# Output bank seeded with the residual by the scalar engine instead of by identity matmuls

A Trainium2 kernel in raw Bass, reviewed for correctness before it was run.

## The reference

~~~python
import numpy as np
import jax
import jax.numpy as jnp
def _softmax(x, axis=-1):
    return jax.nn.softmax(x, axis=axis)
def _gelu(x):
    return jax.nn.gelu(x, approximate=True)
def _silu(x):
    return jax.nn.silu(x)
def _sigmoid(x):
    return jax.nn.sigmoid(x)
def _layernorm(x, axis=-1, eps=1e-05):
    m = jnp.mean(x, axis=axis, keepdims=True)
    v = jnp.var(x, axis=axis, keepdims=True)
    return (x - m) / jnp.sqrt(v + eps)
def _scatter_add(tgt, idx, src, axis=0):
    return tgt.at[idx].add(src)
def _segment_sum(src, seg, n):
    return jax.ops.segment_sum(src, seg, n)
kernel_name = 'mk_prb_d1_jaxref_r8_e799ad'
def setup_inputs(seed: int=0):
    np.random.seed(seed)
    _w = jnp.asarray
    def _L0_attn_setup():
        import jax, jax.numpy as jnp
        import numpy as np
        B, L, D = (4, 512, 128)
        PHAZOR_SCALE_START = 32.0
        PHAZOR_SCALE_END = 2048.0
        key = jax.random.key(seed)
        ks = jax.random.split(key, 7)
        x = jax.random.normal(ks[0], (B, L, D), dtype=jnp.float32)
        phazor_init_re = jax.random.normal(ks[1], (D,), dtype=jnp.float32)
        phazor_init_im = jax.random.normal(ks[2], (D,), dtype=jnp.float32)
        phazor_angle = jax.random.normal(ks[3], (D,), dtype=jnp.float32)
        ln_minus_ln_phazor_abs = jax.random.normal(ks[4], (D,), dtype=jnp.float32)
        last_conv_re = jax.random.normal(ks[5], (D,), dtype=jnp.float32)
        last_conv_im = jax.random.normal(ks[6], (D,), dtype=jnp.float32)
        ln_phazor_scale = jnp.exp(jnp.linspace(np.log(1.0 / PHAZOR_SCALE_START), np.log(1.0 / PHAZOR_SCALE_END), D)).astype(jnp.float32)
        return {'x': x, 'phazor_init_re': phazor_init_re, 'phazor_init_im': phazor_init_im, 'phazor_angle': phazor_angle, 'ln_minus_ln_phazor_abs': ln_minus_ln_phazor_abs, 'last_conv_re': last_conv_re, 'last_conv_im': last_conv_im, 'ln_phazor_scale': ln_phazor_scale}
    _L0_attn_in = _L0_attn_setup()
    def _L0_ffn_setup():
        import jax, jax.numpy as jnp
        import numpy as np
        BLOCK = 16
        _GRID = jnp.array([0.0, 0.5, 1.0, 1.5, 2.0, 3.0, 4.0, 6.0], dtype=jnp.float32)
        _MID = jnp.array([0.25, 0.75, 1.25, 1.75, 2.5, 3.5, 5.0], dtype=jnp.float32)
        def fp4_quant_dequant(x):
            shape = x.shape
            xb = x.reshape(shape[:-1] + (shape[-1] // BLOCK, BLOCK))
            scale = jnp.max(jnp.abs(xb), axis=-1, keepdims=True) / 6.0
            scale = jnp.maximum(scale, jnp.float32(1e-12))
            xn = xb / scale
            idx = jnp.searchsorted(_MID, jnp.abs(xn))
            q = _GRID[idx] * jnp.sign(xn) * scale
            return q.reshape(shape)
        def fp4_linear(x, w):
            xq = fp4_quant_dequant(x)
            wq = fp4_quant_dequant(w)
            return jnp.einsum('bsk,nk->bsn', xq, wq)
        key = jax.random.key(seed)
        k1, k2, k3, k4 = jax.random.split(key, 4)
        H, I = (128, 352)
        x = jax.random.normal(k1, (4, 512, H), dtype=jnp.float32)
        w_gate = jax.random.normal(k2, (I, H), dtype=jnp.float32) * 0.02
        w_up = jax.random.normal(k3, (I, H), dtype=jnp.float32) * 0.02
        w_down = jax.random.normal(k4, (H, I), dtype=jnp.float32) * 0.02
        return {'x': x, 'w_gate': w_gate, 'w_up': w_up, 'w_down': w_down}
    _L0_ffn_in = _L0_ffn_setup()
    _d = {'L0_attn_x': _L0_attn_in['x'], 'L0_attn_phazor_init_re': _L0_attn_in['phazor_init_re'], 'L0_attn_phazor_init_im': _L0_attn_in['phazor_init_im'], 'L0_attn_phazor_angle': _L0_attn_in['phazor_angle'], 'L0_attn_ln_minus_ln_phazor_abs': _L0_attn_in['ln_minus_ln_phazor_abs'], 'L0_attn_last_conv_re': _L0_attn_in['last_conv_re'], 'L0_attn_last_conv_im': _L0_attn_in['last_conv_im'], 'L0_attn_ln_phazor_scale': _L0_attn_in['ln_phazor_scale'], 'L0_ffn_w_gate': _L0_ffn_in['w_gate'], 'L0_ffn_w_up': _L0_ffn_in['w_up'], 'L0_ffn_w_down': _L0_ffn_in['w_down']}
    _x0 = _d['L0_attn_x']
    _d['L0_attn_x'] = jax.random.normal(jax.random.fold_in(jax.random.key(seed), 1), (4, 1024, 128), dtype=_x0.dtype)
    del _x0
    return _d
def reference(L0_attn_x, L0_attn_phazor_init_re, L0_attn_phazor_init_im, L0_attn_phazor_angle, L0_attn_ln_minus_ln_phazor_abs, L0_attn_last_conv_re, L0_attn_last_conv_im, L0_attn_ln_phazor_scale, L0_ffn_w_gate, L0_ffn_w_up, L0_ffn_w_down):
    def _L0_attn_ref(x, phazor_init_re, phazor_init_im, phazor_angle, ln_minus_ln_phazor_abs, last_conv_re, last_conv_im, ln_phazor_scale):
        import jax, jax.numpy as jnp
        import numpy as np
        B, L, D = (4, 512, 128)
        PHAZOR_SCALE_START = 32.0
        PHAZOR_SCALE_END = 2048.0
        b, length, d = x.shape
        dtype = x.dtype
        xc = x.astype(jnp.complex64)
        decay = jnp.exp(ln_minus_ln_phazor_abs)
        phazor = jnp.exp((phazor_angle * 1j - decay) * ln_phazor_scale)
        t = jnp.arange(length, dtype=jnp.float32)[:, None]
        phazor_progression = phazor[None, :] ** t
        phazor_init = phazor_init_re + 1j * phazor_init_im
        filt = phazor_progression * phazor_init[None, :]
        filter_fft = jnp.fft.fft(filt, n=2 * length, axis=0)
        x_fft = jnp.fft.fft(xc, n=2 * length, axis=1)
        conv_filter_x = jnp.fft.ifft(filter_fft[None] * x_fft, axis=1)[:, :length]
        last_conv = (last_conv_re + 1j * last_conv_im)[None, None, :]
        conv_with_past = conv_filter_x + last_conv * phazor_progression[None] * phazor[None, None, :]
        gate = 1.0 - jnp.exp(-decay * ln_phazor_scale)
        y = conv_with_past * gate
        return y.real.astype(dtype)
    def _L0_ffn_ref(x, w_gate, w_up, w_down):
        import jax, jax.numpy as jnp
        import numpy as np
        BLOCK = 16
        _GRID = jnp.array([0.0, 0.5, 1.0, 1.5, 2.0, 3.0, 4.0, 6.0], dtype=jnp.float32)
        _MID = jnp.array([0.25, 0.75, 1.25, 1.75, 2.5, 3.5, 5.0], dtype=jnp.float32)
        def fp4_quant_dequant(x):
            shape = x.shape
            xb = x.reshape(shape[:-1] + (shape[-1] // BLOCK, BLOCK))
            scale = jnp.max(jnp.abs(xb), axis=-1, keepdims=True) / 6.0
            scale = jnp.maximum(scale, jnp.float32(1e-12))
            xn = xb / scale
            idx = jnp.searchsorted(_MID, jnp.abs(xn))
            q = _GRID[idx] * jnp.sign(xn) * scale
            return q.reshape(shape)
        def fp4_linear(x, w):
            xq = fp4_quant_dequant(x)
            wq = fp4_quant_dequant(w)
            return jnp.einsum('bsk,nk->bsn', xq, wq)
        gate = fp4_linear(x, w_gate)
        y = fp4_linear(x, w_up)
        h = jax.nn.silu(gate) * y
        return fp4_linear(h, w_down)
    x = L0_attn_x
    xn = _layernorm(x, axis=-1)
    x = x + _L0_attn_ref(xn, L0_attn_phazor_init_re, L0_attn_phazor_init_im, L0_attn_phazor_angle, L0_attn_ln_minus_ln_phazor_abs, L0_attn_last_conv_re, L0_attn_last_conv_im, L0_attn_ln_phazor_scale) + _L0_ffn_ref(xn, L0_ffn_w_gate, L0_ffn_w_up, L0_ffn_w_down)
    return x
_drawn_inputs = setup_inputs
def setup_inputs(seed=0):
    import zlib
    import numpy as np
    out = dict(_drawn_inputs(seed))
    spreads = {}
    factors = {'L0_attn_last_conv_re': 53.045,
     'L0_attn_last_conv_im': 64.0,
     'L0_ffn_w_gate': 5.634,
     'L0_ffn_w_up': 5.477,
     'L0_ffn_w_down': 5.499,
     'L0_attn_phazor_init_im': 6.199,
     'L0_attn_phazor_angle': 5.148}
    for name, (base, spread) in spreads.items():
        noise = np.random.default_rng([zlib.crc32(name.encode()), seed]).standard_normal(out[name].shape)
        drawn = base * np.exp(spread * noise) if base else spread * noise
        out[name] = jnp.asarray(drawn.astype(out[name].dtype))
    for name, factor in factors.items():
        out[name] = (out[name] * factor).astype(out[name].dtype)
    return out
~~~

## The kernel before

This version passed the check below.

Parts that the change does not touch are left out, as marked.

~~~python
import math
import concourse.bass as bass
from concourse import mybir
from contextlib import ExitStack
def build(nc, x_in, params_in, w_in, out):
    F32, BF16, I32 = mybir.dt.float32, mybir.dt.bfloat16, mybir.dt.int32
    ALU = mybir.AluOpType
    ACT = mybir.ActivationFunctionType
    X_AXIS = mybir.AxisListType.X
    B, L, D = x_in.shape
    P = 128
    I = w_in.shape[1] - 6 * P
    NCH = 3
    ROWS = [min(P, I - P * c) for c in range(NCH)]
    CUT = [min(P * c, I - P) for c in range(NCH)]
    TWICE = P * (NCH - 1) - CUT[-1]
    BLK = 16
    TG = 4
    PAIR = 2
    GT = TG * P
    HALVES = L // GT
    NG = B * HALVES
    NT = B * L // P
    NP = NT // PAIR
    XB = D // BLK
    HB = I // BLK
    WB = w_in.shape[1] // BLK
    HBP = PAIR * HB
    XBG = TG * XB
    GU = 2 * NCH * P
    FIRST = 4
    TINY = 1e-12
    NUDGE = 1.0 + 2.0 ** -22
    K = 2.0 ** 22
    FLOOR = 1.5 * K
    BEND = 2.0 ** 23 / 12
    BASE = 2.0 ** 24 / 3
    ROUND = 1.5 * 2.0 ** 23
    x_tiles = x_in.rearrange("b (h p j) d -> (b h) p j d", j=TG, p=P)
    out_tiles = out.rearrange("b (h p j) d -> (b h) p j d", j=TG, p=P)
    ctx = ExitStack()
    with ctx:
        def sb(name, shape, dt=F32):
            return ctx.enter_context(nc.sbuf_tensor(name, shape, dt))
        def ps(name, shape):
            return ctx.enter_context(nc.psum_tensor(name, shape, F32))
        def sem(name):
            return ctx.enter_context(nc.semaphore(name))
        x_all = sb("x_all", [P, NT, D])
        par = sb("par", [P, 7])
        w_raw = sb("w_raw", [P, WB * BLK])
        w_q = sb("w_q", [P, WB * BLK])
        w_v = sb("w_v", [P, GU])
        w_sq = sb("w_sq", [P, GU], BF16)
        w_big = sb("w_big", [P, GU], BF16)
        w_amax = sb("w_amax", [P, WB])
        w_scale = sb("w_scale", [P, WB])
        w_inv = sb("w_inv", [P, WB])
        wg_T = sb("wg_T", [P, I])
        wu_T = sb("wu_T", [P, I])
        wd_T = sb("wd_T", [P, NCH, D])
        ident = sb("ident", [P, P])
        plus = sb("plus", [P, P], BF16)
        minus = sb("minus", [P, P], BF16)
        consts = sb("consts", [P, 11])
        above = sb("above", [P, HBP + XBG])
        steps = sb("steps", [P, GT + 1], I32)
        turns = sb("turns", [P, GT + 1])
        whole = sb("whole", [P, GT + 1])
        fold = sb("fold", [P, GT + 1])
        diag = [sb(f"diag{k}", [P, P]) for k in range(3)]
        cos_t = sb("cos_t", [P, GT + 1])
        sin_t = sb("sin_t", [P, GT + 1])
        in_tab = sb("in_tab", [P, 2, GT])
        out_tab = sb("out_tab", [P, 2, GT])
        turned = sb("turned", [P, B, 4])
        vec = sb("vec", [P, 24])
        expo = sb("expo", [P, 1], I32)
        bn = sb("bn", [P, NT, 6])
        apart = sb("apart", [P, NT])
        within = sb("within", [P, NT])
        rstd = sb("rstd", [P, NT])
        shift = sb("shift", [P, NT])
        xn = [sb(f"xn{k}", [P, GT]) for k in range(3)]
        xv = [sb(f"xv{k}", [P, GT]) for k in range(3)]
        xsq = sb("xsq", [P, GT])
        xbig = [sb(f"xbig{k}", [P, GT], BF16) for k in range(2)]
        xt = [sb(f"xt{k}", [P, GT]) for k in range(2)]
        xn_T = [sb(f"xn_T{k}", [P, GT]) for k in range(2)]
        xq_T = [sb(f"xq_T{k}", [P, GT]) for k in range(2)]
        u = [sb(f"u{k}", [P, 2, GT]) for k in range(2)]
# ... lines 92 to 105 left out
        hq = [sb(f"hq{k}", [P, PAIR, I]) for k in range(3)]
        hq_T = [sb(f"hq_T{k}", [P, NCH * P]) for k in range(3)]
        ps_u = ps("ps_u", [P, 2 * PAIR, 512])
        ps_g = ps("ps_g", [P, 512])
        ps_x = ps("ps_x", [P, 512])
        ps_h = ps("ps_h", [P, 512])
        ps_o = ps("ps_o", [P, 512])
        s_par = sem("par_loaded")
        s_w = sem("w_loaded")
        s_x = [sem(f"x_loaded{g}") for g in range(NG)]
        s_const = sem("const_columns")
        s_idz = sem("ident_zeroed")
# ... lines 118 to 151 left out
        s_wT = sem("w_transposed")
        s_wTc = sem("w_T_copied")
        s_wcut = sem("w_overlap_cleared")
        s_bn = sem("moments_ready")
# ... lines 156 to 167 left out
        s_xnT = sem("xn_transposed")
        s_xnTc = sem("xn_T_copied")
        s_xqT = sem("xq_transposed")
        s_xqTc = sem("xq_T_copied")
        s_u = sem("u_halves_ready")
        s_scan = [sem(f"scans_done_{n}") for n in ("re", "im")]
        s_y = sem("y_halves_ready")
        s_gate = sem("gate_done")
        s_up = sem("up_done")
        s_silu = sem("silu_done")
        s_h = sem("h_done")
        s_ham = sem("h_amax_ready")
        s_above = sem("h_scales_above_tiny")
        s_den = sem("h_scales_ready")
        s_own = sem("scales_by_vector")
        s_rc = sem("h_inverses_ready")
        s_hv = sem("hv_ready")
        s_big = sem("big_ready")
        s_ht = sem("ht_ready")
        s_hn = sem("hn_ready")
        s_hnp = sem("hn_by_gpsimd")
        s_hsq = sem("h_squared")
        s_hq = sem("hq_ready")
        s_hqe = sem("last_hq_ready")
        s_hT = sem("h_transposed")
        s_hTc = sem("h_T_copied")
        s_down = sem("out_tile_summed")
        s_oc = sem("out_copied")
        s_store = sem("stored")
        block = ctx.enter_context(nc.Block())
        (V_CR, V_CI, V_ANG, V_LND, V_LASTR, V_LASTI, V_SC) = range(7)
        def blocks(ap):
            return ap.rearrange("p (b e) -> p b e", e=BLK)
        def spread(ap):
            return ap.unsqueeze(2).to_broadcast([ap.shape[0], ap.shape[1], BLK])
        def flat(t):
            return t.rearrange("p j n -> p (j n)")
        def col(n):
            return vec[:, n:n + 1]
        def p(n):
            return par[:, n:n + 1]
        theta, decay, gate, neg_gate = col(2), col(10), col(11), col(12)
        first_re, first_im, neg_turn = col(18), col(19), col(20)
        base_c, quarter_c, round_c, unround_c, tiny_c, neg_tiny_c = (consts[:, n:n + 1] for n in range(6))
        def factor_c(n):
            return consts[:, 5 + n:6 + n]
        X_COLS = slice(HBP, HBP + XBG)
        def in_tiles(t):
            return t.rearrange("d (p j) -> d j p", j=TG)
        def slot(q):
            return ps_u[:, q % 2 * PAIR:(q % 2 + 1) * PAIR, :]
        def in_slot(q, j0=0, j1=PAIR):
            return slot(q)[:, j0:j1, 0:I]
# ... lines 221 to 237 left out
        def with_x(q):
            return q % 2 == 1 and FIRST <= (q + 5) // 2 < NG
        def hq_blocks(q, j0=0, j1=PAIR):
            return hq[q % 3][:, j0:j1, :].rearrange("p j (b e) -> p j b e", e=BLK)
        def hn_blocks(q, j0=0, j1=PAIR):
            return hn[q % 3][:, j0:j1, :].rearrange("p j (b e) -> p j b e", e=BLK)
        def w_bank(n):
            return ps_u[:, n, 0:NCH * D]
        def w_cols(n):
            return slice(n * NCH * D, (n + 1) * NCH * D)
        LAST = NP - 1
        CLEFT = 17
        OWN = (0, 1, 2, 3, LAST)
# ... lines 251 to 254 left out
        SETTLED = 4
        U_ONCE = (2, 3, 4, 5, 6, 7)
        Y_ONCE = (1, 2, 3, 4, 5, 6)
# ... lines 258 to 261 left out
        BACK = (12, 13, 14,)
        def n_back(q):
            return sum(1 for k in BACK if k <= q)
        def hn_count(q, n=None):
            return done(q, n) - n_back(q)
        def x_part(g, n):
            return ((0, GT // 2), (GT // 2, GT))[n] if g == 0 else (0, GT)
        def x_done(g, n=1):
            return g + 1 + n
        @block.sync
        def _(sp):
            for g in range(NG):
                if g == HALVES:
                    sp.dma_start(w_raw[:, :], w_in[:, :]).then_inc(s_w, 16)
                sp.dma_start(x_all[:, g * TG:(g + 1) * TG, :], x_tiles[g]).then_inc(s_x[g], 16)
            for g in range(NG - 1):
                sp.wait_ge(s_oc, g + 1)
                sp.dma_start(out_tiles[g], x_all[:, g * TG:(g + 1) * TG, :]).then_inc(s_store, 16)
            for n, (j0, j1) in enumerate(((0, 2), (2, 3), (3, 4))):
                sp.wait_ge(s_oc, NG + n + 1)
                sp.dma_start(out_tiles[NG - 1][:, j0:j1, :],
                             x_all[:, (NG - 1) * TG + j0:(NG - 1) * TG + j1, :]).then_inc(s_store, 16)
            sp.wait_ge(s_store, 16 * (NG + 2))
        @block.gpsimd
        def _(pool):
            pool.iota(steps[:, :], pattern=[[1, GT + 1]], base=0, channel_multiplier=0).then_inc(s_iota, 1)
            pool.memset(ident[:, :], 0.0).then_inc(s_idz, 1)
            for c, value in ((base_c, BASE), (quarter_c, math.pi / 2), (round_c, ROUND), (unround_c, -ROUND),
                             (tiny_c, TINY * NUDGE), (neg_tiny_c, -TINY * NUDGE)):
                pool.memset(c, value).then_inc(s_const, 1)
            for n in range(1, 6):
                pool.memset(factor_c(n), 1.0 / math.factorial(n)).then_inc(s_const, 1)
            pool.wait_ge(s_idz, 1)
            pool.affine_select(out=ident[:, :], in_=ident[:, :], compare_op=ALU.not_equal, fill=1.0,
                               base=0, pattern=[[-1, P]], channel_multiplier=1).then_inc(s_ident, 1)
            pool.wait_ge(s_theta, 2)
            pool.wait_ge(s_iota, 1)
            pool.tensor_scalar(turns[:, :], steps[:, :], theta, 0.0, ALU.mult, ALU.add).then_inc(s_turns, 1)
            n_v = [0]
            def v_step(ins):
                n_v[0] += 1
                ins.then_inc(s_vec, 1)
                pool.wait_ge(s_vec, n_v[0])
            LN2_HI = 0.693145751953125
            LN2_LO = math.log(2.0) - LN2_HI
            def decay_rates():
                pool.wait_ge(s_dexp, 1)
                v_step(pool.tensor_tensor(col(3), col(0), p(V_SC), ALU.mult))
                v_step(pool.tensor_scalar(col(4), col(3), 87.0, -87.0, ALU.min, ALU.max))
                v_step(pool.tensor_scalar(col(5), col(4), 1.0 / math.log(2.0), ROUND, ALU.mult, ALU.add))
                v_step(pool.tensor_scalar(col(6), col(5), 1.0, -ROUND, ALU.mult, ALU.add))
                v_step(pool.tensor_scalar(col(7), col(6), LN2_HI, None, ALU.mult))
                v_step(pool.tensor_tensor(col(7), col(7), col(4), ALU.subtract))
                v_step(pool.tensor_scalar(col(8), col(6), LN2_LO, col(7), ALU.mult, ALU.add))
# ... lines 316 to 419 left out
            def cut_down():
                pool.wait_ge(s_wTc, 3)
                pool.memset(wd_T[0:TWICE, NCH - 1, :], 0.0).then_inc(s_wcut, 1)
            decay_rates()
            part_turns()
# ... lines 425 to 459 left out
            for q in range(SETTLED, NP):
                g = q // 2
                if q % 2 == 0:
                    if g - 1 in Y_ONCE:
                        modulate_both(g - 1)
                    else:
                        modulate(g - 1, 0)
                        modulate(g - 1, 1)
                    if g + 2 < NG:
                        divide_x(g + 2)
                    if g not in U_ONCE:
# ... lines 471 to 474 left out
                else:
                    if g + 2 < NG:
                        shift_x(g + 2)
                        shift_back_x(g + 2)
# ... lines 479 to 483 left out
                    scale_h(q - 1)
                    if g + 2 < NG:
                        scale_x(g + 2)
                    if g + 1 < NG:
                        if g + 1 in U_ONCE:
                            demodulate_both(g + 1)
# ... lines 490 to 494 left out
        def _(act):
# ... lines 496 to 499 left out
            TURN = 2 * math.pi * (1 - 2.0 ** -22)
# ... lines 501 to 523 left out
            def diagonal(n):
                act.wait_ge(s_ident, 1)
                act.mul(diag[n][:, :], ident[:, :], (p(V_CR), p(V_CI))[n]).then_inc(s_diag, 1)
            def neg_diagonal():
                act.wait_ge(s_diag, 1)
                act.mul(diag[2][:, :], diag[0][:, :], -1.0).then_inc(s_diag, 1)
            def copy_in_table(n):
                act.wait_ge(s_tab, n + 1)
                act.copy(in_tab[:, n, :], ps_o[:, :]).then_inc(s_intab, 1)
            def out_table_re():
                act.wait_ge(s_decay, 1)
# ... lines 535 to 556 left out
            def decay_column(q, j):
# ... lines 558 to 562 left out
                else:
                    act.wait_ge(s_wT, 1)
                act.copy(slot(q)[:, j, 511:512], decay).then_inc(s_dcol, 1)
            def signed_ident(n):
                act.wait_ge(s_ident, 1)
                act.mul((plus, minus)[n][:, :], ident[:, :], (1.0, -1.0)[n]).then_inc(s_signs, 1)
            def square_w(n):
                act.wait_ge(s_wv, n + 1)
# ... lines 571 to 575 left out
            def copy_weight(n):
                src, dst = ((ps_u[:, 3, :], wg_T[:, :]), (ps_h, wu_T[:, :]), (ps_o, flat(wd_T[:, :, :])))[n]
                act.wait_ge(s_wT, n + 1)
                act.copy(dst, src[:, 0:dst.shape[1]]).then_inc(s_wTc, 1)
            def square_down():
                act.wait_ge(s_dv, 1)
# ... lines 582 to 585 left out
            def normalise(t):
                g, j = t // TG, t % TG
                act.wait_ge(s_stats, 1 if t < 2 * TG else 2)
                if g >= 3 and j == 0:
                    act.wait_ge(s_xv, x_done(g - 3))
                    act.wait_ge(s_xnT, g - 2)
                    act.wait_ge(s_xam, g - 2)
                act.activation(xn[g % 3][:, j * D:(j + 1) * D], x_all[:, t, :], ACT.Identity,
                               scale=rstd[:, t:t + 1], bias=shift[:, t:t + 1]).then_inc(s_xn, 1)
            def square_x(g, n=1):
# ... lines 596 to 607 left out
            def copy_xnT(g):
                act.wait_ge(s_xnT, g + 1)
                if g >= 2:
                    act.wait_ge(s_u, 2 * (g - 1))
                act.copy(in_tiles(xn_T[g % 2][:, :]), ps_x[:, :].rearrange("d (j p) -> d j p", j=TG)).then_inc(s_xnTc, 1)
            def copy_xqT(g, n=1):
                c0, c1 = x_part(g, n)
                act.wait_ge(s_xqT, x_done(g, n))
                if g >= 2:
                    act.wait_ge(s_up, TG * (g - 1))
                act.copy(xq_T[g % 2][:, c0:c1], ps_x[:, c0:c1]).then_inc(s_xqTc, 1)
            def silu_tile(t):
                q, j = t // PAIR, t % PAIR
                act.wait_ge(s_gate, t + 1)
                if q >= 2 and j == 0:
                    act.wait_ge(s_h, q - 1)
                act.activation(silu[q % 2][:, j, :], ps_g[:, 0:I], ACT.Silu).then_inc(s_silu, 1)
            def copy_hT(t):
                act.wait_ge(s_hT, t + 1)
                if t >= 3:
                    act.wait_ge(s_down, t - 2)
                act.copy(hq_T[t % 3][:, :], h_bank(t)[:, 0:NCH * P]).then_inc(s_hTc, 1)
            def square_h(q):
                act.wait_ge(s_hv, done(q))
# ... lines 632 to 640 left out
                        act.wait_ge(s_hn, hn_count(q - 2))
                if q in BACK:
                    act.wait_ge(s_hsq, n_back(q))
                    act.activation(big[q % 2][:, :, :], hsq[:, :, :], ACT.Identity, bias=base_c).then_inc(s_big, 1)
                    return
                act.wait_ge(s_hv, done(q, n))
                act.activation(big[q % 2][:, j0:j1, :], in_slot(q, j0, j1), ACT.Abs, scale=K).then_inc(s_big, 1)
            def scales_above(q):
                n = HBP + (XBG if with_x(q) else 0)
                act.wait_ge(s_ham, q + 1)
                if with_x(q):
                    act.wait_ge(s_xam, (q + 5) // 2 + 1)
                if n_late(q) > 1:
                    act.wait_ge(s_den, n_late(q) - 1)
                act.activation(above[:, 0:n], maxima(q)[:, 0:n], ACT.Relu, scale=NUDGE / 6,
                               bias=neg_tiny_c).then_inc(s_above, 1)
            def scales(q):
                n = HBP + (XBG if with_x(q) else 0)
                act.wait_ge(s_above, n_late(q))
                act.wait_ge(s_hq, q - 3)
                if with_x(q):
                    act.wait_ge(s_xq, x_done((q + 5) // 2 - 2))
                act.activation(den[q % 4][:, 0:n], above[:, 0:n], ACT.Identity, bias=tiny_c).then_inc(s_den, 1)
            def copy_tile_out(t, bank):
                act.wait_ge(s_down, t + 1)
                act.copy(x_all[:, t, :], bank[:, 0:D]).then_inc(s_oc, 1)
            def copy_out(g):
                act.wait_ge(s_down, TG * (g + 1))
                act.copy(flat(x_all[:, g * TG:(g + 1) * TG, :]), ps_o[:, :]).then_inc(s_oc, 1)
            signed_ident(0)
            signed_ident(1)
            turns_up()
            whole_turns()
            horner(5)
            horner(4)
            horner(3)
            horner(2)
            horner(1)
            horner(0)
            diagonal(0)
            diagonal(1)
            neg_diagonal()
            normalise(0)
            normalise(1)
            normalise(2)
            normalise(3)
            sine()
            fold_turns()
            cosine()
            normalise(4)
            normalise(5)
            square_w(0)
            big_w(0)
# ... lines 694 to 736 left out
            big_x(2)
            copy_weight(2)
            silu_tile(6)
            copy_hT(0)
            silu_tile(7)
            copy_hT(1)
            turn_im(0)
            turn_re(0)
            copy_xqT(2)
            big_h(2)
            normalise(16)
            normalise(17)
            normalise(18)
            normalise(19)
            silu_tile(8)
            copy_hT(2)
            square_x(3)
            big_x(3)
            silu_tile(9)
            copy_hT(3)
            copy_xnT(2)
            normalise(20)
            normalise(21)
            big_h(3)
            normalise(22)
            normalise(23)
            for q in range(SETTLED, NP):
                g = q // 2
                if q < LAST:
                    silu_tile(2 * q + 2)
                copy_hT(2 * q - 4)
                if q % 2 == 0:
                    copy_out(g - 2)
                    if g % HALVES:
                        turn_im(g // HALVES)
                        turn_re(g // HALVES)
                    silu_tile(2 * q + 3)
                    copy_hT(2 * q - 3)
                    scales_above(q)
                    scales(q)
                    if g + 1 < NG:
                        copy_xqT(g + 1)
                    if g + 2 < NG:
                        square_x(g + 2)
                        big_x(g + 2)
                else:
                    if g + 4 < NG:
                        normalise((g + 4) * TG)
                        normalise((g + 4) * TG + 1)
                    if q < LAST:
                        silu_tile(2 * q + 3)
                    copy_hT(2 * q - 3)
                    if g + 4 < NG:
                        normalise((g + 4) * TG + 2)
                    if q < LAST:
                        scales_above(q)
                        scales(q)
                    if g + 1 < NG:
                        copy_xnT(g + 1)
                    if g + 4 < NG:
                        normalise((g + 4) * TG + 3)
                    if q == LAST:
                        copy_out(NG - 2)
                        copy_hT(NT - 4)
                if q in BACK:
                    square_h(q)
                if q < LAST:
                    big_h(q)
            big_h(LAST, 0)
            big_h(LAST, 1)
            copy_hT(NT - 3)
            copy_tile_out(NT - 4, ps_o)
            copy_tile_out(NT - 3, slot(LAST - 1)[:, 0, :])
            copy_hT(NT - 2)
            copy_hT(NT - 1)
            copy_tile_out(NT - 2, ps_x)
            copy_tile_out(NT - 1, ps_g)
        @block.tensor
        def _(pe):
            pe.wait_ge(s_ident, 1)
            def warm(bank, n):
                for _n in range(n):
                    pe.transpose(bank[:, 0:P], ident[:, :], ident[:, :])
            def place_w(n):
                pe.wait_ge(s_wv, n + 1)
                pe.matmul(w_bank(n), ident[:, :], w_v[:, w_cols(n)], start=True, stop=False)
            def round_w(n):
                pe.wait_ge(s_signs, 2)
                pe.wait_ge(s_wbig, n + 1)
                pe.matmul(w_bank(n), plus[:, :], w_big[:, w_cols(n)], start=False, stop=False)
                pe.matmul(w_bank(n), minus[:, :], w_big[:, w_cols(n)], start=False, stop=True).then_inc(s_wr, 1)
            def place_down():
                pe.wait_ge(s_dv, 1)
                pe.wait_ge(s_intab, 2)
                pe.matmul(ps_o[:, 0:I], ident[:, :], wd_v[:, :], start=True, stop=False)
            def round_down():
                pe.wait_ge(s_dbig, 1)
                pe.matmul(ps_o[:, 0:I], plus[:, :], wd_big[:, :], start=False, stop=False)
                pe.matmul(ps_o[:, 0:I], minus[:, :], wd_big[:, :], start=False, stop=True).then_inc(s_dr, 1)
            def turn_weight(n):
                if n < 2:
                    pe.wait_ge(s_wq, n + 1)
                else:
                    pe.wait_ge(s_dq, 1)
                for c in range(NCH):
                    if n < 2:
                        dst = (ps_u[:, 3, :], ps_h)[n]
                        w = w_q[0:ROWS[c], (n * NCH + c) * D:(n * NCH + c + 1) * D]
                        m = pe.transpose(dst[:, c * P:c * P + ROWS[c]], w, ident[0:ROWS[c], 0:ROWS[c]])
                    else:
                        w = w_q[:, 2 * NCH * D + CUT[c]:2 * NCH * D + CUT[c] + P]
                        m = pe.transpose(ps_o[:, c * P:(c + 1) * P], w, ident[:, :])
                m.then_inc(s_wT, 1)
            def turn_xn(g):
                pe.wait_ge(s_xn, TG * (g + 1))
                pe.wait_ge(s_xqTc, x_done(g))
                for j in range(TG):
                    m = pe.transpose(ps_x[:, j * P:(j + 1) * P], xn[g % 3][:, j * D:(j + 1) * D], ident[:, :])
                m.then_inc(s_xnT, 1)
            def turn_xq(g, n=1):
# ... lines 857 to 860 left out
                for c in range(c0, c1, P):
                    m = pe.transpose(ps_x[:, c:c + P], xv[g % 3][:, c:c + P], ident[:, :])
                m.then_inc(s_xqT, 1)
            def x_cols(t):
# ... lines 865 to 870 left out
            def gate_tile(t):
                if t == 0:
                    pe.wait_ge(s_wTc, 1)
                wait_for_xq(t)
                if t > 0:
                    pe.wait_ge(s_silu, t)
                pe.matmul(ps_g[:, 0:I], x_cols(t), wg_T[:, :], start=True, stop=True).then_inc(s_gate, 1)
            def up_tile(t):
                q, j = t // PAIR, t % PAIR
                if t == 0:
                    pe.wait_ge(s_wTc, 2)
                wait_for_xq(t)
                if t < 2 * PAIR:
                    pe.wait_ge(s_dcol, t + 1)
                if q >= 2 and j == 0:
                    if q - 2 in BACK:
                        pe.wait_ge(s_ht, done(q - 2))
                    else:
                        pe.wait_ge(s_hn, hn_count(q - 2))
                pe.matmul(slot(q)[:, j, 0:I], x_cols(t), wu_T[:, :], start=True, stop=True).then_inc(s_up, 1)
            def in_table(n):
                (d0, d1) = ((diag[0], diag[1]), (diag[1], diag[2]))[n]
                if n == 0:
                    pe.wait_ge(s_diag, 3)
                    pe.wait_ge(s_sin, 1)
                    pe.wait_ge(s_cos, 1)
                else:
                    pe.wait_ge(s_intab, 1)
                pe.matmul(ps_o[:, :], d0[:, :], cos_t[:, 0:GT], start=True, stop=False)
                pe.matmul(ps_o[:, :], d1[:, :], sin_t[:, 0:GT], start=False, stop=True).then_inc(s_tab, 1)
            def turn_h(t):
                q, j = t // PAIR, t % PAIR
                if t == 0:
                    pe.wait_ge(s_stats, 2)
                if t == NT - 1:
                    pe.wait_ge(s_hqe, 1)
                    pe.wait_ge(s_hq, NP + 1)
                elif j == 0:
                    pe.wait_ge(s_hq, q + 1)
                if 0 < t < NT - 1:
                    pe.wait_ge(s_hTc, t)
                for c in range(NCH):
                    m = pe.transpose(h_bank(t)[:, c * P:(c + 1) * P], hq[q % 3][:, j, CUT[c]:CUT[c] + P], ident[:, :])
                m.then_inc(s_hT, 1)
            def place(t):
                if t < NT - 3:
                    return ps_o[:, t % TG * P:(t % TG + 1) * P]
                return (slot(LAST - 1)[:, 0, 0:D], ps_x[:, 0:D], ps_g[:, 0:D])[t - (NT - 3)]
            def sum_parts(t):
                g, j = t // TG, t % TG
                if t == 0:
                    pe.wait_ge(s_wTc, 3)
                if j == 0:
                    pe.wait_ge(s_y, 2 * (g + 1))
                    if t > 0:
                        pe.wait_ge(s_oc, g)
                if t == NT - 3:
                    pe.wait_ge(s_y, 2 * NG)
                    pe.wait_ge(s_ht, LAST)
                if t == NT - 2:
                    pe.wait_ge(s_y, 2 * NG)
                    pe.wait_ge(s_xnTc, NG)
                if t == NT - 1:
                    pe.wait_ge(s_y, 2 * NG)
                    pe.wait_ge(s_silu, NT)
                o = place(t)
                pe.matmul(o, ident[:, :], x_all[:, t, :], start=True, stop=False)
                pe.matmul(o, in_tiles(y[g % 3][:, 0, :])[:, j, :], ident[:, :], start=False, stop=False,
                          is_transpose=True)
                pe.matmul(o, in_tiles(y[g % 3][:, 1, :])[:, j, :], ident[:, :], start=False, stop=False,
                          is_transpose=True)
            def sum_down(t):
                pe.wait_ge(s_hTc, t + 1)
                if t == 0:
                    pe.wait_ge(s_wcut, 1)
                for c in range(NCH):
                    m = pe.matmul(place(t), hq_T[t % 3][:, c * P:(c + 1) * P], wd_T[:, c, :],
                                  start=False, stop=(c == NCH - 1))
                m.then_inc(s_down, 1)
            warm(ps_o, 16)
            place_w(0)
            place_w(1)
            in_table(0)
            round_w(0)
            round_w(1)
            turn_weight(0)
            turn_xq(0, 0)
            turn_weight(1)
            gate_tile(0)
            up_tile(0)
            gate_tile(1)
            turn_xq(0, 1)
            up_tile(1)
            gate_tile(2)
            in_table(1)
            turn_xn(0)
            for q in range(NP):
                a, b = 2 * q - 4, 2 * q - 3
                if q < LAST:
                    gate_tile(2 * q + 3)
                else:
                    sum_parts(NT - 2)
                    sum_parts(NT - 1)
                if q >= 2:
                    turn_h(b)
                if q >= 4 and q % 2 == 0 and q // 2 + 1 < NG:
                    turn_xq(q // 2 + 1)
                if q < LAST:
                    up_tile(2 * q + 2)
                    up_tile(2 * q + 3)
                if q in (0, 2):
                    turn_xq(q // 2 + 1)
                if q + 1 < LAST and (q < SETTLED or q % 2 == 1):
                    gate_tile(2 * q + 4)
                if q >= 2:
                    sum_parts(a)
                    sum_down(a)
                    sum_parts(b)
                    sum_down(b)
                if q % 2 == 0 and q // 2 + 1 < NG:
                    turn_xn(q // 2 + 1)
                if q >= SETTLED and q % 2 == 0 and q + 1 < LAST:
                    gate_tile(2 * q + 4)
                if q >= 1:
                    turn_h(2 * q - 2)
                if q == 0:
                    place_down()
                    round_down()
                if q == 1:
                    turn_weight(2)
            sum_parts(NT - 4)
            turn_h(NT - 3)
            sum_parts(NT - 3)
            sum_down(NT - 4)
            sum_down(NT - 3)
            turn_h(NT - 2)
            turn_h(NT - 1)
            sum_down(NT - 2)
            sum_down(NT - 1)
        @block.vector
        def _(dve):
            def angle_rates():
                dve.wait_ge(s_par, 16)
                dve.tensor_tensor(col(1), p(V_ANG), p(V_SC), ALU.mult).then_inc(s_theta, 1)
            def turn_rates():
                dve.wait_ge(s_theta, 1)
                dve.tensor_scalar(theta, col(1), 1.0 / (2 * math.pi), None, ALU.mult).then_inc(s_theta, 1)
            def moments(t):
                if t % TG == 0:
                    dve.wait_ge(s_x[t // TG], 16)
                dve.bn_stats(bn[:, t, :], x_all[:, t, :]).then_inc(s_bn, 1)
            SPLIT = 2 * TG
            TILES = (slice(0, SPLIT), slice(SPLIT, NT))
            n_ln = [0, 0]
            def ln_step(n, ins):
                n_ln[n] += 1
                ins.then_inc(s_ln[n], 1)
# ... lines 1028 to 1031 left out
            def sum_means(n):
                dve.wait_ge(s_bn, TILES[n].stop)
                if n == 1:
                    dve.wait_ge(s_wTc, 2)
                ts, means, rests, gaps, var, part = of_stats(n, 0)
                ln_step(n, dve.tensor_reduce(means, bn[:, ts, 1:5:3], X_AXIS, ALU.add))
# ... lines 1038 to 1072 left out
            def w_maxima():
                dve.wait_ge(s_w, 16)
                dve.tensor_reduce(w_amax[:, :], blocks(w_raw[:, :]), X_AXIS, ALU.max,
                                  apply_absolute_value=True).then_inc(s_wstep, 1)
            def w_scales_up():
                dve.wait_ge(s_wstep, 1)
# ... lines 1079 to 1086 left out
            def divide_w(n):
                dve.wait_ge(s_winv, 1)
                dve.tensor_tensor(blocks(w_v[:, w_cols(n)]), blocks(w_raw[:, w_cols(n)]),
                                  spread(w_inv[:, n * NCH * XB:(n + 1) * NCH * XB]), ALU.mult).then_inc(s_wv, 1)
            def scale_w(n):
                dve.wait_ge(s_wr, n + 1)
                dve.tensor_tensor(blocks(w_q[:, w_cols(n)]), blocks(w_bank(n)),
                                  spread(w_scale[:, n * NCH * XB:(n + 1) * NCH * XB]), ALU.mult).then_inc(s_wq, 1)
            def scale_down():
                dve.wait_ge(s_dr, 1)
                dve.tensor_tensor(blocks(w_q[:, GU:]), blocks(ps_o[:, 0:I]), spread(w_scale[:, GU // BLK:]),
                                  ALU.mult).then_inc(s_dq, 1)
            def x_amax(g, dst):
                dve.wait_ge(s_xn, TG * (g + 1))
                dve.tensor_reduce(dst, blocks(xn[g % 3][:, :]), X_AXIS, ALU.max,
                                  apply_absolute_value=True).then_inc(s_xam, 1)
            def first_x_place(g):
                return maxima(max(g - 1, 1))[:, X_COLS]
# ... lines 1105 to 1119 left out
            def amax_h(q):
                dve.wait_ge(s_h, q + 1)
                dve.tensor_reduce(maxima(q)[:, 0:HBP].rearrange("p (j b) -> p j b", b=HB), slot_blocks(q),
                                  X_AXIS, ALU.max, apply_absolute_value=True).then_inc(s_ham, 1)
            def scales(q):
                n = HBP + (XBG if with_x(q) else 0)
# ... lines 1126 to 1220 left out
            for q in range(SETTLED):
# ... lines 1222 to 1238 left out
                if q == 0:
                    statistics(1)
                if q == 1 or q == 2:
                    scan(g, q, 0)
                if q % 2 == 1:
                    scan(g, q, 1)
            for q in range(SETTLED, NP):
# ... lines 1246 to 1253 left out
                if q % 2 == 0:
                    scan(g, q, 0)
                if q % 2 == 1 and q < LAST or q == LAST - 1:
                    scan(g, q, 1)
                if q in OWN:
# ... lines 1259 to 1266 left out
def kernel(L0_attn_x, L0_attn_phazor_init_re, L0_attn_phazor_init_im, L0_attn_phazor_angle,
# ... lines 1268 to 1283 left out
    weights = np.ascontiguousarray(np.concatenate(
        [chunks(np.asarray(L0_ffn_w_gate)), chunks(np.asarray(L0_ffn_w_up)), np.asarray(L0_ffn_w_down)], axis=1))
    nc = bacc.Bacc("TRN2", target_bir_lowering=False, num_devices=1)
    F32 = mybir.dt.float32
    ins = {"x_in": x, "params_in": params, "w_in": weights}
    aps = [nc.dram_tensor(name, a.shape, F32, kind="ExternalInput").ap() for name, a in ins.items()]
    o = nc.dram_tensor("out", x.shape, F32, kind="ExternalOutput").ap()
# ... lines 1291 to 1294 left out
~~~

## The change

Each output tile's sum used to begin with an fp32 identity matmul that placed the residual x in PSUM. This version opens the whole `ps_o` bank once per group of four tiles with a cheap bf16 zero matmul. That sets the written bits on all 512 columns, and the scalar engine then copies x into the bank. The two transposes and the down projection add on top, so the tensor engine loses most of its fp32 residual matmuls. The last three tiles sit in other banks and keep the old form.

~~~diff
--- before.py
+++ after.py
@@ -61,8 +61,9 @@
         wd_T = sb("wd_T", [P, NCH, D])
         ident = sb("ident", [P, P])
         plus = sb("plus", [P, P], BF16)
         minus = sb("minus", [P, P], BF16)
+        nil = sb("nil", [P, GT], BF16)
         consts = sb("consts", [P, 11])
         above = sb("above", [P, HBP + XBG])
         steps = sb("steps", [P, GT + 1], I32)
         turns = sb("turns", [P, GT + 1])
@@ -190,8 +191,11 @@
         s_hq = sem("hq_ready")
         s_hqe = sem("last_hq_ready")
         s_hT = sem("h_transposed")
         s_hTc = sem("h_T_copied")
+        s_nil = sem("nil_ready")
+        s_open = sem("out_bank_opened")
+        s_seed = sem("out_bank_has_x")
         s_down = sem("out_tile_summed")
         s_oc = sem("out_copied")
         s_store = sem("stored")
         block = ctx.enter_context(nc.Block())
@@ -285,8 +289,9 @@
         @block.gpsimd
         def _(pool):
             pool.iota(steps[:, :], pattern=[[1, GT + 1]], base=0, channel_multiplier=0).then_inc(s_iota, 1)
             pool.memset(ident[:, :], 0.0).then_inc(s_idz, 1)
+            pool.memset(nil[:, :], 0.0).then_inc(s_nil, 1)
             for c, value in ((base_c, BASE), (quarter_c, math.pi / 2), (round_c, ROUND), (unround_c, -ROUND),
                              (tiny_c, TINY * NUDGE), (neg_tiny_c, -TINY * NUDGE)):
                 pool.memset(c, value).then_inc(s_const, 1)
             for n in range(1, 6):
@@ -663,8 +668,12 @@
                 act.activation(den[q % 4][:, 0:n], above[:, 0:n], ACT.Identity, bias=tiny_c).then_inc(s_den, 1)
             def copy_tile_out(t, bank):
                 act.wait_ge(s_down, t + 1)
                 act.copy(x_all[:, t, :], bank[:, 0:D]).then_inc(s_oc, 1)
+            def seed_out(g):
+                act.wait_ge(s_open, g + 1)
+                n = 1 if g == NG - 1 else TG
+                act.copy(ps_o[:, 0:n * D], flat(x_all[:, g * TG:g * TG + n, :])).then_inc(s_seed, 1)
             def copy_out(g):
                 act.wait_ge(s_down, TG * (g + 1))
                 act.copy(flat(x_all[:, g * TG:(g + 1) * TG, :]), ps_o[:, :]).then_inc(s_oc, 1)
             signed_ident(0)
@@ -759,15 +768,17 @@
             normalise(21)
             big_h(3)
             normalise(22)
             normalise(23)
+            seed_out(0)
             for q in range(SETTLED, NP):
                 g = q // 2
                 if q < LAST:
                     silu_tile(2 * q + 2)
                 copy_hT(2 * q - 4)
                 if q % 2 == 0:
                     copy_out(g - 2)
+                    seed_out(g - 1)
                     if g % HALVES:
                         turn_im(g // HALVES)
                         turn_re(g // HALVES)
                     silu_tile(2 * q + 3)
@@ -796,8 +807,9 @@
                     if g + 4 < NG:
                         normalise((g + 4) * TG + 3)
                     if q == LAST:
                         copy_out(NG - 2)
+                        seed_out(NG - 1)
                         copy_hT(NT - 4)
                 if q in BACK:
                     square_h(q)
                 if q < LAST:
@@ -915,16 +927,20 @@
             def place(t):
                 if t < NT - 3:
                     return ps_o[:, t % TG * P:(t % TG + 1) * P]
                 return (slot(LAST - 1)[:, 0, 0:D], ps_x[:, 0:D], ps_g[:, 0:D])[t - (NT - 3)]
+            def open_out(g):
+                pe.wait_ge(s_nil, 1)
+                if g == 0:
+                    pe.wait_ge(s_wTc, 3)
+                else:
+                    pe.wait_ge(s_oc, g)
+                pe.matmul(ps_o[:, :], plus[:, :], nil[:, :], start=True, stop=False).then_inc(s_open, 1)
             def sum_parts(t):
                 g, j = t // TG, t % TG
-                if t == 0:
-                    pe.wait_ge(s_wTc, 3)
                 if j == 0:
                     pe.wait_ge(s_y, 2 * (g + 1))
-                    if t > 0:
-                        pe.wait_ge(s_oc, g)
+                    pe.wait_ge(s_seed, g + 1)
                 if t == NT - 3:
                     pe.wait_ge(s_y, 2 * NG)
                     pe.wait_ge(s_ht, LAST)
                 if t == NT - 2:
@@ -933,9 +949,10 @@
                 if t == NT - 1:
                     pe.wait_ge(s_y, 2 * NG)
                     pe.wait_ge(s_silu, NT)
                 o = place(t)
-                pe.matmul(o, ident[:, :], x_all[:, t, :], start=True, stop=False)
+                if t >= NT - 3:
+                    pe.matmul(o, ident[:, :], x_all[:, t, :], start=True, stop=False)
                 pe.matmul(o, in_tiles(y[g % 3][:, 0, :])[:, j, :], ident[:, :], start=False, stop=False,
                           is_transpose=True)
                 pe.matmul(o, in_tiles(y[g % 3][:, 1, :])[:, j, :], ident[:, :], start=False, stop=False,
                           is_transpose=True)
@@ -944,9 +961,9 @@
                 if t == 0:
                     pe.wait_ge(s_wcut, 1)
                 for c in range(NCH):
                     m = pe.matmul(place(t), hq_T[t % 3][:, c * P:(c + 1) * P], wd_T[:, c, :],
-                                  start=False, stop=(c == NCH - 1))
+                                  start=False, stop=(c == NCH - 1 and (t >= NT - 4 or t % TG == TG - 1)))
                 m.then_inc(s_down, 1)
             warm(ps_o, 16)
             place_w(0)
             place_w(1)
@@ -982,8 +999,10 @@
                     turn_xq(q // 2 + 1)
                 if q + 1 < LAST and (q < SETTLED or q % 2 == 1):
                     gate_tile(2 * q + 4)
                 if q >= 2:
+                    if a % TG == 0:
+                        open_out(a // TG)
                     sum_parts(a)
                     sum_down(a)
                     sum_parts(b)
                     sum_down(b)
@@ -997,8 +1016,9 @@
                     place_down()
                     round_down()
                 if q == 1:
                     turn_weight(2)
+            open_out(NG - 1)
             sum_parts(NT - 4)
             turn_h(NT - 3)
             sum_parts(NT - 3)
             sum_down(NT - 4)
~~~

## The check

The check is the build for the chip, then a run in the instruction-level simulator with its race detector on. The run must end, and the outputs must be finite and agree with the reference within bounds. The ways it can end:

A. it passes
B. a data race: two accesses to the same memory (SBUF, PSUM or DRAM) that nothing orders, a PSUM bank conflict among them
C. a semaphore race: a wait that different increments can meet, or an increment or clear that is not ordered with a wait and can change what the wait sees
D. deadlock or hang: instructions wait on each other for ever, whether the build finds the cycle, the simulator stops, or the run times out
E. NaN or inf turns up in an output or on the way
F. wrong values: finite, but they differ from the reference by more than the check allows
G. a read of memory that was never written or still holds another tile's data, or an access out of bounds
H. the build refuses the kernel: no space, an operand or instruction that the hardware rules do not allow, or a check of the builder such as low-precision accumulation
I. the chip stops the program with an error

## The review, before the run

**PSUM accumulation.** `open_out` writes all 512 columns of `ps_o` on 128 partitions with `start=True`, which sets every written bit. The Trainium skill's PSUM page says ScalarE writes leave these bits alone, so the later `start=False` work adds onto the copied x. No other `start=True` reaches `ps_o` inside a group, because tiles 29 to 31 use other banks. The fp32 transposes already accumulated in the old version. Safe.

**Operands of the opener.** `nil` is bf16, 1 KiB per partition, set by `pool.memset(nil...)` and covered by `s_nil`. `plus` is covered by the earlier PE wait `s_signs >= 2` in `round_w`. Both operands are bf16 and the output is exactly one bank. Safe.

**Reuse of `ps_o`.** The opener waits for `s_wTc >= 3` (g = 0) or `s_oc >= g`, so the previous reader has finished. ACT writes only after `s_open >= g + 1`, and PE adds only after `s_seed >= g + 1`. No bank conflict found.

**Counts.** `open_out` runs at q = 2, 4, ..., 14 for g = 0..6 and once after the loop for g = 7, giving 8. `seed_out` runs once before the ACT loop, at q = 4, ..., 14 for g = 1..6, and at q = 15 for g = 7, giving 8. Totals match. For g = 7 one tile is seeded, which is all that `place(28)` uses.

**Order of the two streams, steady state.** At q = 4, ACT does `silu_tile(10)`, `copy_hT(4)`, `copy_out(0)`, `seed_out(1)`. Before `open_out(1)`, PE needs `s_silu >= 11`, `s_hTc >= 5`, earlier `big_h` results and `s_oc >= 1`. ACT issues all of these before `seed_out(1)`. The tail also works: `copy_out(6)` needs `s_down >= 28`, which the q = 15 sums provide before `open_out(7)`.

**Order of the two streams, prologue.** This place deserves the least trust.

- PE at q = 2 has a = 0, b = 1. It runs `gate_tile(7)`, `turn_h(1)`, `up_tile(6)`, `up_tile(7)`, `turn_xq(2)`, `gate_tile(8)`, `open_out(0)`. Then `sum_parts(0)` stands at `pe.wait_ge(s_seed, g + 1)`, that is `s_seed >= 1`.
- Only after the sums of tiles 0 and 1 does PE reach `turn_xn(2)` and `turn_h(2 * q - 2)`, which is `turn_h(2)`. So far only `turn_h(0)` (q = 1) and `turn_h(1)` have run, so `s_hT` can be at most 2.
- ACT runs `silu_tile(7)`, `copy_hT(1)`, ..., `silu_tile(8)`, `copy_hT(2)`, ..., `silu_tile(9)`, `copy_hT(3)`, `copy_xnT(2)`, `normalise(20)` to `normalise(23)`, and only then `seed_out(0)`.
- `copy_hT(2)` waits for `act.wait_ge(s_hT, t + 1)`, that is `s_hT >= 3`. The third increment comes from `turn_h(2)`, which sits behind `sum_parts(0)` in PE's program.

PE therefore waits for `s_seed` from ACT, while ACT waits for `s_hT` from PE. Each stream is in order, and no other engine raises either semaphore. `silu_tile(9)`, `copy_hT(3)` and `copy_xnT(2)` add further waits of the same kind: `gate_tile(9)` and `turn_h(3)` belong to q = 3, and `turn_xn(2)` follows the same sums. Before the change `sum_parts(0)` did not depend on this part of ACT's stream, so there was no cycle.

The stop would show `s_open` = 1, `s_seed` = 0 and `s_hT` = 2. Placing `seed_out(0)` after `copy_xqT(2)` and before `copy_hT(2)` would break the cycle.

**What could come first.** Nothing new runs before that point except the `nil` memset and the opener, both ordered. A builder objection to the long-open accumulation group is possible but unlikely. SBUF and semaphore growth are small. Numerics would be fine, since x enters as an exact fp32 copy.

Chances: A 2%, B 1%, C 1%, D 93%, E 0.5%, F 1%, G 0.5%, H 1%, I 0%.

Forecast: D.

## The result

The version deadlocked.

~~~text
DeadlockException: Deadlock detected!
simulate(): machine quiescent with 14 timeline(s) still parked — deadlock:
  core 0 I-1112: parked on DeviceAcquire { device: Engine { engine: PE, component: WAIT_STAGE }, role: OTHER, parts: DeviceParts { mask: 65535, mode: 0 } }
  core 0 I-1112: parked on SemWait { wait: SyncWait { sync_type: semaphore, id: 192, ant_name: Some("out_bank_has_x"), wait_mode: sem_ge_imm, wait_value: Some(1), wait_reg: None }, receive_overhead_ns: 29 }
  core 0 I-1113: parked on DeviceAcquire { device: Engine { engine: PE, component: WAIT_STAGE }, role: OTHER, parts: DeviceParts { mask: 65535, mode: 0 } }
  core 0 I-1115: parked on DeviceAcquire { device: Engine { engine: PE, component: WAIT_STAGE }, role: OTHER, parts: DeviceParts { mask: 65535, mode: 0 } }
  core 0 I-1878: parked on SemWait { wait: SyncWait { sync_type: semaphore, id: 172, ant_name: Some("up_done"), wait_mode: sem_ge_imm, wait_value: Some(9), wait_reg: None }, receive_overhead_ns: 11 }
  core 0 I-202: parked on SemWait { wait: SyncWait { sync_type: semaphore, id: 159, ant_name: Some("xbig_ready"), wait_mode: sem_ge_imm, wait_value: Some(5), wait_reg: None }, receive_overhead_ns: 35 }
  core 0 I-204: parked on DeviceAcquire { device: Engine { engine: Pool, component: WAIT_STAGE }, role: OTHER, parts: DeviceParts { mask: 65535, mode: 0 } }
  core 0 I-206: parked on DeviceAcquire { device: Engine { engine: Pool, component: WAIT_STAGE }, role: OTHER, parts: DeviceParts { mask: 65535, mode: 0 } }
  core 0 I-208: parked on DeviceAcquire { device: Engine { engine: Pool, component: WAIT_STAGE }, role: OTHER, parts: DeviceParts { mask: 65535, mode: 0 } }
  core 0 I-210: parked on DeviceAcquire { device: Engine { engine: Pool, component: WAIT_STAGE }, role: OTHER, parts: DeviceParts { mask: 65535, mode: 0 } }
  core 0 I-547: parked on SemWait { wait: SyncWait { sync_type: semaphore, id: 188, ant_name: Some("h_transposed"), wait_mode: sem_ge_imm, wait_value: Some(3), wait_reg: None }, receive_overhead_ns: 8 }
  core 0 I-549: parked on DeviceAcquire { device: Engine { engine: Activation, component: WAIT_STAGE }, role: OTHER, parts: DeviceParts { mask: 65535, mode: 0 } }
  core 0 I-62: parked on SemWait { wait: SyncWait { sync_type: semaphore, id: 194, ant_name: Some("out_copied"), wait_mode: sem_ge_imm, wait_value: Some(1), wait_reg: None }, receive_overhead_ns: 0 }
  Core 0: PE waits for ACT, ACT waits for PE.
[cut]
~~~

## The repair

A later version passed the same check. Against the failing version:

~~~diff
--- before.py
+++ after.py
@@ -746,36 +746,36 @@
             big_x(2)
             copy_weight(2)
             silu_tile(6)
             copy_hT(0)
             silu_tile(7)
             copy_hT(1)
             turn_im(0)
             turn_re(0)
             copy_xqT(2)
+            seed_out(0)
             big_h(2)
             normalise(16)
             normalise(17)
             normalise(18)
             normalise(19)
             silu_tile(8)
             copy_hT(2)
             square_x(3)
             big_x(3)
             silu_tile(9)
             copy_hT(3)
             copy_xnT(2)
             normalise(20)
             normalise(21)
             big_h(3)
             normalise(22)
             normalise(23)
-            seed_out(0)
             for q in range(SETTLED, NP):
                 g = q // 2
                 if q < LAST:
                     silu_tile(2 * q + 2)
                 copy_hT(2 * q - 4)
                 if q % 2 == 0:
                     copy_out(g - 2)
                     seed_out(g - 1)
                     if g % HALVES:
@@ -994,35 +994,36 @@
                     turn_xq(q // 2 + 1)
                 if q < LAST:
                     up_tile(2 * q + 2)
                     up_tile(2 * q + 3)
                 if q in (0, 2):
                     turn_xq(q // 2 + 1)
                 if q + 1 < LAST and (q < SETTLED or q % 2 == 1):
                     gate_tile(2 * q + 4)
                 if q >= 2:
-                    if a % TG == 0:
+                    if a % TG == 0 and a > 0:
                         open_out(a // TG)
                     sum_parts(a)
                     sum_down(a)
                     sum_parts(b)
                     sum_down(b)
                 if q % 2 == 0 and q // 2 + 1 < NG:
                     turn_xn(q // 2 + 1)
                 if q >= SETTLED and q % 2 == 0 and q + 1 < LAST:
                     gate_tile(2 * q + 4)
                 if q >= 1:
                     turn_h(2 * q - 2)
                 if q == 0:
                     place_down()
                     round_down()
                 if q == 1:
                     turn_weight(2)
+                    open_out(0)
             open_out(NG - 1)
             sum_parts(NT - 4)
             turn_h(NT - 3)
             sum_parts(NT - 3)
             sum_down(NT - 4)
             sum_down(NT - 3)
             turn_h(NT - 2)
             turn_h(NT - 1)
             sum_down(NT - 2)
~~~

## Which parts matter

Each of these was run through the same check:

- only the part of the repair at lines 755 to 755 (from `big_h(2)`) of the failing version: failed with a data race ("PsumBankConflict: PSUM bank conflict (core 0): Activation WRITE(ps_o) and the earlier PE WRITE(ps_o) both use PSUM bank 7, partitions 0-31, and nothing orders them: the earlier instruction is PE instruction #116 and engine Activation is only synchronized with PE instructions through #103. Two engines may not access one 2048-byte PSUM bank within the same 32-partition quadrant at the same time, reads included and whether or not their bytes overlap (here partitions 0-127 on PE and 0-127 on Activation): the bank is one single-ported RAM per partition and th")
- only the part of the repair at lines 772 to 772 (from `seed_out(0)`) of the failing version: deadlocked, as before
- only the part of the repair at lines 1003 to 1003 (from `if a % TG == 0:`) of the failing version: deadlocked, as before
- the repair without its part at lines 755 to 755 (from `big_h(2)`) of the failing version: deadlocked, as before
- the repair without its part at lines 772 to 772 (from `seed_out(0)`) of the failing version: failed with a data race ("PsumBankConflict: PSUM bank conflict (core 0): Activation WRITE(ps_o) and the earlier PE WRITE(ps_o) both use PSUM bank 7, partitions 0-31, and nothing orders them: the earlier instruction is PE instruction #116 and engine Activation is only synchronized with PE instructions through #103. Two engines may not access one 2048-byte PSUM bank within the same 32-partition quadrant at the same time, reads included and whether or not their bytes overlap (here partitions 0-127 on PE and 0-127 on Activation): the bank is one single-ported RAM per partition and th")
- the repair without its part at lines 1020 to 1020 (from `open_out(NG - 1)`) of the failing version: deadlocked, as before

## Why

The fault is the place of one call. In ACT's straight-line prologue, `seed_out(0)` stands after `normalise(23)` and is the last line before `for q in range(SETTLED, NP):`. `copy_hT(2)`, `copy_hT(3)` and `copy_xnT(2)` all stand above it.

PE's order at q = 2, where a = 0 and b = 1, is `gate_tile(7)`, `turn_h(1)`, `up_tile(6)`, `up_tile(7)`, `turn_xq(2)`, `gate_tile(8)`, `open_out(0)`, `sum_parts(0)`, then the rest of tiles 0 and 1. Only after those come `turn_xn(2)` and `turn_h(2 * q - 2)`, which is `turn_h(2)`.

- On PE, `sum_parts(0)` comes before `turn_h(2)`. It waits at `pe.wait_ge(s_seed, g + 1)`, that is 1, and only `seed_out(0)` can give the first increment.
- On ACT, `copy_hT(2)` comes before `seed_out(0)`. It waits at `act.wait_ge(s_hT, t + 1)`, that is 3. `turn_h(0)` at q = 1 and `turn_h(1)` at q = 2 give two increments, and the third comes from `turn_h(2)`.

So each engine waits for an increment that stands behind the other's wait. The tool prints both: `out_bank_has_x` with wait value 1 (I-1112) and `h_transposed` with wait value 3 (I-547), then "PE waits for ACT, ACT waits for PE."

The other semaphore waits fit victims. `up_done` 9 needs `up_tile(8)`, which PE issues at q = 3. `out_copied` 1 needs `copy_out(0)`. `xbig_ready` 5 equals `x_done(3)`, and `big_x(3)` follows `copy_hT(2)`, though the line that raises that semaphore is left out. Before the change `sum_parts(0)` had no wait on `seed_out(0)`, so this cycle did not exist.

The repair moves `seed_out(0)` to just after `copy_xqT(2)`, ahead of `big_h(2)` and `copy_hT(2)`. It also moves `open_out(0)` from q = 2 to the end of q = 1. The runs separate the parts:

- The new call at 755 breaks the cycle. Alone, with the opener still at q = 2, the program got past the deadlock and failed later with a bank conflict. Without this part the repair deadlocked again.
- The deletion at 772 removes a second seed of the same bank. With both calls present, the later one finds `s_open` already at 1 and writes with nothing to order it against PE's sums of tiles 2 and 3. Counting PE instructions from 1, #103 is the last transpose of `turn_h(3)`, which ACT has seen through `copy_hT(3)`. #116 is the last matmul of `sum_down(3)`, which ACT has not. This matches the message in both runs that kept the old call. By the code, the extra call also raises `s_seed` once too often.
- 1003 and 1020 together move the opener. 1003 alone deadlocked. The repair without 1020 has no `open_out(0)` at all, so `seed_out(0)` can never start, and it deadlocked. These runs show that an opener must exist, not that it had to move.

The smallest cure the evidence supports is 755 with 772, the opener left at q = 2 (not run). The run of 755 alone shows PE reaching the opener in that position.

The repair is a cure: it takes the third `s_hT` increment out of what the seed needs, and it removes no wait that orders a bank. The `nil` memset, the openers and seeds of groups 1 to 7, and the changed `stop` flags have no part in the fault. The repair leaves them as they were and passes.

The evidence does not settle what the opener's move gains, nor whether 755 with 772 would pass to the end.

## On a chip

The kernel would hang on a chip too, since each wait needs an increment that stands behind the other wait. This rests on the code's order and on the Trainium skill's "TensorE: Matmul & The Clock Gate": ScalarE's queue is strict FIFO, and TensorE may pull weight loads ahead but keeps its matmuls in program order.

## The review in hindsight

The review was right. The deciding step was to write out both in-order streams for the one trip where the prologue meets PE's loop, and to count `s_hT`: "So far only `turn_h(0)` (q = 1) and `turn_h(1)` have run, so `s_hT` can be at most 2." Set against `copy_hT(2)`, which needs 3 and stands above `seed_out(0)`, that closes the cycle. The tool printed the same two waits with the same values.

It did not stop at the totals, which came to 8 openers and 8 seeds and balanced, nor at the steady state, which holds. The window it named for the call, after `copy_xqT(2)` and before `copy_hT(2)`, contains the place the repair chose. It left the opener where it was; that exact pair of edits was not run, but the run of the part at 755 alone agrees that the cycle breaks without moving the opener.

## What to carry to other kernels

When a change adds a handshake between two in-order engines, write out both streams around the first handshake and check that nothing standing before the signal on one engine needs something standing after the wait on the other. Balanced totals do not show this: here 8 openers met 8 seeds and the first one still deadlocked. Look hardest at the seam between a hand-unrolled prologue and a loop, where the two engines may be at different trips. When such a call is moved, delete the old one: the two runs that kept both raced on the bank.
